# Overlapping the weight preparation and the edge-table transposes with the node projection loop, plus earlier x loads

A Trainium2 kernel in raw Bass, reviewed for correctness before it was run.

## The reference

~~~python
import numpy as np
import jax
import jax.numpy as jnp
def _softmax(x, axis=-1):
    return jax.nn.softmax(x, axis=axis)
def _gelu(x):
    return jax.nn.gelu(x, approximate=True)
def _silu(x):
    return jax.nn.silu(x)
def _sigmoid(x):
    return jax.nn.sigmoid(x)
def _layernorm(x, axis=-1, eps=1e-05):
    m = jnp.mean(x, axis=axis, keepdims=True)
    v = jnp.var(x, axis=axis, keepdims=True)
    return (x - m) / jnp.sqrt(v + eps)
def _scatter_add(tgt, idx, src, axis=0):
    return tgt.at[idx].add(src)
def _segment_sum(src, seg, n):
    return jax.ops.segment_sum(src, seg, n)
kernel_name = 'mk_gnn_resnorm_d2_gnn_r8_7746ac'
def setup_inputs(seed: int=0):
    np.random.seed(seed)
    _w = jnp.asarray
    def _rec_inputs():
        import jax
        import jax.numpy as jnp
        _gk = jax.random.key(seed)
        x = -0.0002117 + 1 * jax.random.normal(jax.random.fold_in(_gk, 1), (12500, 256), jnp.float32)
        src = jax.random.randint(jax.random.fold_in(_gk, 2), (200000,), 0, 12500, jnp.int32)
        dst = jax.random.randint(jax.random.fold_in(_gk, 3), (200000,), 0, 12500, jnp.int32)
        _o = jnp.argsort(dst, stable=True)
        src = src[_o]
        dst = dst[_o]
        return (x, src, dst)
    x, src, dst = _rec_inputs()
    def _L0_gnn_setup():
        import jax, jax.numpy as jnp
        import numpy as np
        N, D_DIM, K, R = (12500, 256, 4, 16)
        E_RAND = 200000
        ETA, LAM, C = (0.5, 0.1, 0.5)
        key = jax.random.key(seed)
        k1, k2, k3, k4 = jax.random.split(key, 4)
        Z = jax.random.normal(k1, (N, D_DIM), jnp.float32)
        U = jax.random.normal(k2, (K, D_DIM, R), jnp.float32) / np.float32(np.sqrt(D_DIM))
        Dmat = jax.random.normal(k3, (D_DIM, D_DIM), jnp.float32) / np.float32(np.sqrt(D_DIM))
        head_w = jnp.ones((K,), jnp.float32) / K
        rnd = jax.random.randint(k4, (2, E_RAND), 0, N)
        loops = jnp.stack([jnp.arange(N), jnp.arange(N)])
        edge_index = jnp.concatenate([rnd, loops], axis=1)
        return {'Z': Z, 'U': U, 'Dmat': Dmat, 'head_w': head_w, 'edge_index': edge_index}
    _L0_gnn_all = _L0_gnn_setup()
    _L0_gnn_in = {k: v for k, v in _L0_gnn_all.items() if k in ('U', 'Dmat', 'head_w')}
    del _L0_gnn_all
    def _L1_gnn_setup():
        import jax, jax.numpy as jnp
        import numpy as np
        N, IN_CH, HEADS, OUT_CH, E = (6250, 256, 4, 64, 100000)
        key = jax.random.key(seed)
        k1, k2, k3, k4, k5 = jax.random.split(key, 5)
        x = jax.random.normal(k1, (N, IN_CH), dtype=jnp.float32)
        edge_index = jax.random.randint(k2, (2, E), 0, N, dtype=jnp.int64)
        bw = float(np.sqrt(6.0 / (IN_CH + HEADS * OUT_CH)))
        ba = float(np.sqrt(6.0 / (HEADS + OUT_CH)))
        weight = jax.random.uniform(k3, (IN_CH, HEADS * OUT_CH), jnp.float32, -bw, bw)
        attn_l = jax.random.uniform(k4, (HEADS, OUT_CH), jnp.float32, -ba, ba)
        attn_r = jax.random.uniform(k5, (HEADS, OUT_CH), jnp.float32, -ba, ba)
        return {'x': x, 'edge_index': edge_index, 'weight': weight, 'attn_l': attn_l, 'attn_r': attn_r}
    _L1_gnn_all = _L1_gnn_setup()
    _L1_gnn_in = {k: v for k, v in _L1_gnn_all.items() if k in ('weight', 'attn_l', 'attn_r')}
    del _L1_gnn_all
    return {'x': x, 'src': src, 'dst': dst, 'L0_gnn_U': _L0_gnn_in['U'], 'L0_gnn_Dmat': _L0_gnn_in['Dmat'], 'L0_gnn_head_w': _L0_gnn_in['head_w'], 'L1_gnn_weight': _L1_gnn_in['weight'], 'L1_gnn_attn_l': _L1_gnn_in['attn_l'], 'L1_gnn_attn_r': _L1_gnn_in['attn_r']}
def reference(x, src, dst, L0_gnn_U, L0_gnn_Dmat, L0_gnn_head_w, L1_gnn_weight, L1_gnn_attn_l, L1_gnn_attn_r):
    import jax
    import jax.numpy as jnp
    def _L0_gnn_ref(Z, U, Dmat, head_w, edge_index):
        import jax, jax.numpy as jnp
        import numpy as np
        N, D_DIM, K, R = (12500, 256, 4, 16)
        E_RAND = 200000
        ETA, LAM, C = (0.5, 0.1, 0.5)
        src, dst = (edge_index[0], edge_index[1])
        scale = np.float32(np.sqrt(R))
        ZU = jnp.einsum('nd,kdr->knr', Z, U)
        zs = ZU[:, src, :]
        zd = ZU[:, dst, :]
        logits = (zs * zd).sum(-1) / scale
        seg_max = jax.vmap(lambda l: jax.ops.segment_max(l, dst, num_segments=N))(logits)
        exp_l = jnp.exp(logits - seg_max[:, dst])
        seg_sum = jax.vmap(lambda e: jax.ops.segment_sum(e, dst, num_segments=N))(exp_l)
        alpha = exp_l / (seg_sum[:, dst] + 1e-16)
        weighted = alpha[..., None] * zs
        agg = jax.vmap(lambda w_: jax.ops.segment_sum(w_, dst, num_segments=N))(weighted)
        w = jax.nn.softmax(head_w)
        ssa = jnp.einsum('k,knr,kdr->nd', w, agg, U)
        Z_half = (1.0 - C) * Z + C * ssa
        DZ = Z_half @ Dmat.T
        residual = Z_half - DZ @ Dmat
        grad_step = Z_half + ETA * (residual @ Dmat)
        return jax.nn.relu(grad_step - ETA * LAM)
    def _L1_gnn_ref(x, edge_index, weight, attn_l, attn_r):
        import jax, jax.numpy as jnp
        import numpy as np
        N, IN_CH, HEADS, OUT_CH, E = (6250, 256, 4, 64, 100000)
        heads, out_ch = attn_l.shape
        n = x.shape[0]
        xt = jnp.matmul(x, weight).reshape(-1, heads, out_ch)
        row, col = (edge_index[0], edge_index[1])
        alpha_l = jnp.einsum('ehd,hd->eh', xt[row], attn_l)
        alpha_r = jnp.einsum('ehd,hd->eh', xt[col], attn_r)
        alpha = jax.nn.softmax(jax.nn.leaky_relu(alpha_l + alpha_r, 0.01), axis=1)
        tmp = jnp.einsum('nh,nhd->nd', alpha[:n], xt[col[:n]])
        out = jnp.broadcast_to(tmp[:, None, :], (n, heads, out_ch))
        return out.reshape(n, heads * out_ch)
    edge_index = jnp.stack([src, dst])
    x = _layernorm(x + _L0_gnn_ref(x, L0_gnn_U, L0_gnn_Dmat, L0_gnn_head_w, edge_index), axis=-1)
    x = _layernorm(x + _L1_gnn_ref(x, edge_index, L1_gnn_weight, L1_gnn_attn_l, L1_gnn_attn_r), axis=-1)
    return x
_drawn_inputs = setup_inputs
def setup_inputs(seed=0):
    import zlib
    import numpy as np
    out = dict(_drawn_inputs(seed))
    spreads = {'L0_gnn_head_w': (0.25, 0.6)}
    factors = {'L0_gnn_U': 2.913}
    for name, (base, spread) in spreads.items():
        noise = np.random.default_rng([zlib.crc32(name.encode()), seed]).standard_normal(out[name].shape)
        drawn = base * np.exp(spread * noise) if base else spread * noise
        out[name] = jnp.asarray(drawn.astype(out[name].dtype))
    for name, factor in factors.items():
        out[name] = (out[name] * factor).astype(out[name].dtype)
    return out
~~~

## The kernel before

This version passed the check below.

Parts that the change does not touch are left out, as marked.

~~~python
from contextlib import ExitStack
import numpy as np
import concourse.bass as bass
from concourse import mybir
from concourse.alu_op_type import AluOpType as ALU
F32 = mybir.dt.float32
I32 = mybir.dt.int32
BF16 = mybir.dt.bfloat16
ACT = mybir.ActivationFunctionType
AX_X = mybir.AxisListType.X
P = 128
N = 12500
E = 200000
D = 256
DC = D // P
K, R = 4, 16
KR = K * R
H, O = 4, 64
HO = H * O
NT = -(-N // P)
ET = -(-E // P)
LASTN = N - (NT - 1) * P
B = 32
S = -(-(ET + NT) // P) * P
SG = S // P
NB = S // B
G = 8
NG = B // G
Q = 4
NSPARE = 4
ZP = 3
AW = KR + K
XW = HO + H
WW = XW + H
NEG = -1e30
PAD = P * (NT + 2)
ETA, LAM, EPS = 0.5, 0.1, 1e-5
T7 = 7
NG7 = NT // T7
DENSE_FIRST = 3
assert NT % (2 * T7) == 0 and S % (2 * B) == 0 and ET + NT <= S and E % P in (0, 64)
def spread(ap, axis, n):
    shape = list(ap.shape)
    shape[axis] = n
    return ap.broadcast_to(shape)
class Count:
    def __init__(self):
        self.base, self.n, self.i, self.per = 0, 0, None, 0
    def loop(self, i, per):
        self.base, self.n, self.i, self.per = self.base + self.n, 0, i, per
    def end(self, trips):
        assert self.n == self.per, (self.n, self.per)
        self.base, self.n, self.i, self.per = self.base + self.per * trips, 0, None, 0
# ... lines 54 to 56 left out
def program(nc, x, src, dst, u, dmat, head_w, weight, attn_l, attn_r, out):
    ctx = ExitStack()
    with ctx:
        def sb(name, shape, dt=F32):
            return ctx.enter_context(nc.sbuf_tensor(name, shape, dt))
        def sem(name):
            return ctx.enter_context(nc.semaphore(name))
        dst_rows = nc.dram_tensor("dst_rows", (S, P), I32).ap()
        src_rows = nc.dram_tensor("src_rows", (S, P), I32).ap()
        reset_rows = nc.dram_tensor("reset_rows", (S, P), F32).ap()
        z_table = nc.dram_tensor("z_table", (NT * P, KR), F32).ap()
        xT_store = nc.dram_tensor("xT_store", (NT, P, D), F32).ap()
        xt_table = nc.dram_tensor("xt_table", (NT * P, XW), F32).ap()
        al_table = nc.dram_tensor("al_table", (NT * P, H), F32).ap()
# ... lines 71 to 154 left out
            assert xat[0] <= 2 * T7 * D
            return a
        prod = xpart(G * KR).rearrange("p (j c) -> p j c", j=G)
        fwd0, fwd, rev0, rev, xexp, eexp = [xpart(P) for _ in range(6)]
        xTb_flat = xTb[:, :, :, :].rearrange("p h t d -> p (h t d)")
        state = xTb_flat[:, 0:AW * (B + 1)].rearrange("p (c j) -> p c j", c=AW)
        yat = AW * (B + 1)
        resets = xTb_flat[:, yat:yat + 2 * (P + 1)].rearrange("p (h e) -> p h e", h=2)
        yat += 2 * (P + 1)
        logits = xTb_flat[:, yat:yat + 2 * P].rearrange("p (h q) -> p h q", h=2)
        dm = sb("dm", [P, DC, D])
        ur = sb("ur", [P, DC, K, R])
        wx = sb("wx", [P, DC, WW])
        attn = sb("attn", [1, 2 * HO])
        hw = sb("hw", [1, 3, K])
        hsum = sb("hsum", [1, 3])
        gs = sb("gs", [P, DC, D])
        mz = sb("mz", [P, DC, D])
        w3 = sb("w3", [KR, D])
        wtmp = gs
        rec = sb("rec", [P, 2, T7, K])
        agn = sb("agn", [P, 2, T7, KR])
        lastcol = sb("lastcol", [P, SG + 1])
        aT = [sslot[0:KR, 0:T7 * P].bitcast(F32), tspace[0:KR, 0:T7 * P].bitcast(F32)]
        stats = sb("stats", [P, T7, 6])
# ... lines 180 to 186 left out
        psum = [ctx.enter_context(nc.psum_tensor(f"bank{i}", [P, 512], F32)) for i in range(8)]
# ... lines 188 to 236 left out
        FULL = E // P
        HALF = E - FULL * P
        G12 = (SG - 1) * P
        def rows_of(table, t, n):
            return table[bass.ds(t * P, n * P), :].rearrange("(t p) c -> p t c", p=P)
        block = ctx.enter_context(nc.Block())
        @block.sync
        def _(sp):
# ... lines 245 to 249 left out
            for c in range(DC):
                sp.dma_start(ur[:, c, :, :], u[:, c * P:(c + 1) * P, :].rearrange("k p r -> p k r")).then_inc(u_in, 16)
            def load_x(buf, g, signal):
                if type(g) is int and g == NG7 - 1:
                    sp.dma_start(xin[:, buf, 0:T7 - 1, :], rows_of(x, g * T7, T7 - 1)).then_inc(signal[buf], 16)
# ... lines 255 to 261 left out
            sp.dma_start(src_rows.rearrange("(g p) e -> p g e", p=P), src_sb[:, :, :]).then_inc(rows_out, 16)
            sp.dma_start(dm[:, :, :], dmat.rearrange("(c p) d -> p c d", p=P)).then_inc(weights_in, 16)
            sp.dma_start(wx[:, :, 0:HO], weight.rearrange("(c p) d -> p c d", p=P)).then_inc(weights_in, 16)
            sp.dma_start(attn[0:1, 0:HO], attn_r.rearrange("(a h) o -> a (h o)", a=1)).then_inc(weights_in, 16)
            sp.dma_start(attn[0:1, HO:2 * HO], attn_l.rearrange("(a h) o -> a (h o)", a=1)).then_inc(weights_in, 16)
            sp.dma_start(hw[0:1, 0, :], head_w.rearrange("(a h) -> a h", a=1)).then_inc(weights_in, 16)
            def dense_out(i, h):
                g = 2 * i + h
                sp.wait_ge(zu_copied, g + 1)
                sp.dma_start(rows_of(z_table, g * T7, T7), zf[:, bass.ds(g * T7, T7), :]).then_inc(z_out, 16)
                sp.dma_start(xT_store[bass.ds(g * T7, T7), :, :].rearrange("t p d -> p t d"), xTb[:, h, :, :]).then_inc(xT_out[h], 16)
            with nc.sync.Fori(0, NG7 // 2 - 2) as i:
                for h in range(2):
                    dense_out(i, h)
                    load_x(h, 2 * i + h + 2, x_in)
            for h in range(2):
                dense_out(NG7 // 2 - 2, h)
                load_x(h, NG7 - 2 + h, x_in)
            for h in range(2):
                dense_out(NG7 // 2 - 1, h)
            sp.wait_ge(reset_ready, 1)
            sp.dma_start(reset_rows.rearrange("(g p) e -> p g e", p=P), cont[:, :, :]).then_inc(resets_out, 16)
            sp.wait_ge(resets_out, 16)
            def load_resets(b, h):
                sp.dma_start(resets[:, h, 0:P], spread(reset_rows[bass.ds(b * B, B), :].rearrange("j (a e) -> j a e", a=1), 1, K)
                             ).then_inc(resets_in[h], 16)
            for h in range(2):
                sp.wait_ge(xT_out[h], 16 * (NG7 // 2))
            for b in range(2):
                load_resets(b, b)
# ... lines 292 to 332 left out
            g = NG7 - 1
            sp.dma_start(rows_of(out, g * T7, T7 - 1), x1[:, g * T7:NT - 1, :]).then_inc(out_sent[1], 16)
            sp.dma_start(out[N - LASTN:N, :], x1[0:LASTN, NT - 1, :]).then_inc(out_sent[1], 16)
            sp.wait_ge(out_sent[0], 16 * (NG7 // 2))
            sp.wait_ge(out_sent[1], 16 * (NG7 // 2 + 1))
            sp.wait_ge(z_out, 16 * NG7)
        @block.gpsimd
        def _(pool):
            nc.gpsimd.iota(iota_i[:, :], [[1, P]], base=0, channel_multiplier=0).then_inc(iotas, 1)
            nc.gpsimd.iota(stepno_i[:, :], [[P, SG]], base=0, channel_multiplier=1).then_inc(iotas, 1)
            pool.wait_ge(iotas, 2)
            nc.gpsimd.iota(arow, [[0, S // NSPARE], [1, NSPARE]], base=NT + 1, channel_multiplier=0).then_inc(iotas, 1)
            pool.wait_ge(walk_ready, 1)
            pool.wait_ge(rows_out, 32)
            for table, tile in ((dst_rows, dst_step), (src_rows, src_step)):
# ... lines 348 to 367 left out
            def normalise_sums(g, h):
                nc.gpsimd.tensor_tensor(agn[:, h, :, :].rearrange("p t (k r) -> p t k r", r=R),
                                        acc[:, bass.ds(g * T7, T7), 0:KR].rearrange("p t (k r) -> p t k r", r=R),
                                        spread(rec[:, h, :, :].rearrange("p t (k a) -> p t k a", a=1), 3, R), ALU.mult).then_inc(agn_ready, 1)
            def keep_rows(g, h):
                pool.wait_ge(x1_ready, (g + 1) * T7)
# ... lines 374 to 399 left out
        def _(dve):
            vn = Count()
            PERIOD_STEPS = 3 + 10 + 3
            V = nc.vector
            V.memset(dst_sb[:, SG - 1, :], PAD)
            V.memset(src_sb[:, SG - 1, :], 0).then_inc(pads_set, 1)
            V.memset(ones[:, :], 1.0).then_inc(v_step, 1)
            vn.next()
            V.memset(relu_bias[:, :], -ETA * LAM)
# ... lines 409 to 420 left out
            V.tensor_scalar(pno[:, 1:2], stepno[:, 0:1], 1.0, None, ALU.add)
            V.tensor_scalar(pno[:, 2:3], stepno[:, 0:1], float(P - 1), None, ALU.subtract).then_inc(v_step, 1)
            dve.wait_ge(v_step, vn.next())
            V.tensor_scalar(ident[:, :], iota_row[:, :], pno[:, 0:1], None, ALU.is_equal)
            V.tensor_scalar(ident_b[:, :], iota_row[:, :], pno[:, 0:1], None, ALU.is_equal)
            V.tensor_scalar(shift[:, :], iota_row[:, :], pno[:, 1:2], None, ALU.is_equal)
            V.tensor_scalar(corner[:, :], iota_row[:, :], pno[:, 2:3], None, ALU.is_equal).then_inc(consts, 1)
            dve.wait_ge(consts, 1)
            dve.wait_ge(edges_in, 96)
            V.tensor_scalar(lastt_i[:, :], dst_sb[:, :, P - 1], 7, None, ALU.arith_shift_right).then_inc(v_step, 1)
            dve.wait_ge(v_step, vn.next())
            V.tensor_tensor(lastt[:, :], lastt_i[:, :], stepno[:, :], ALU.add).then_inc(v_step, 1)
            dve.wait_ge(v_step, vn.next())
            for g in range(SG):
# ... lines 435 to 441 left out
            dve.wait_ge(v_step, vn.next())
            for g in range(SG):
                V.tensor_scalar(junk[:, :], ulast[:, :], stepno[:, g:g + 1], 0.0, ALU.is_lt, ALU.add,
                                accum_out=istep[:, g:g + 1]).then_inc(v_step, 1)
                dve.wait_ge(v_step, vn.next())
            V.tensor_copy(istep_i[:, :], istep[:, :]).then_inc(walk_ready, 1)
            V.tensor_tensor(tstep[:, :], stepno[:, :], istep[:, :], ALU.subtract).then_inc(v_step, 1)
            dve.wait_ge(v_step, vn.next())
            V.tensor_scalar(tstep[:, :], tstep[:, :], float(NT), None, ALU.min).then_inc(v_step, 1)
            dve.wait_ge(v_step, vn.next())
            V.tensor_scalar(tneg[:, :], tstep[:, :], -float(P), None, ALU.mult).then_inc(v_step, 1)
            dve.wait_ge(v_step, vn.next())
            dve.wait_ge(tiles_gathered, 32 * SG)
            for g in range(SG):
                last = V.tensor_scalar(dloc[:, g, :], dst_step[:, g, :], tneg[:, g:g + 1], None, ALU.add)
            last.then_inc(v_step, 1)
            dve.wait_ge(v_step, vn.next())
            V.memset(lastcol[:, 0:1], 0.0)
            V.tensor_copy(lastcol[:, 1:SG + 1], dloc[:, :, P - 1]).then_inc(dloc_ready, 1)
            V.tensor_copy(srcf[:, :, :], src_step[:, :, :]).then_inc(dloc_ready, 1)
            dve.wait_ge(dloc_ready, 2)
            V.tensor_scalar(okrow[:, :, :], dloc[:, :, :], 0.0, None, ALU.is_ge).then_inc(v_step, 1)
            dve.wait_ge(v_step, vn.next())
            V.scalar_tensor_tensor(okrow[:, :, :], dloc[:, :, :], float(P - 1), okrow[:, :, :], ALU.is_le, ALU.mult).then_inc(v_step, 1)
            dve.wait_ge(v_step, vn.next())
            dve.wait_ge(plast_ready, 1)
            V.tensor_copy(plast[:, :], psum[7][:, 0:SG]).then_inc(tab_read, 1)
            dve.wait_ge(tab_read, 1)
            V.tensor_tensor(cont[:, :, 1:P], dloc[:, :, 1:P], dloc[:, :, 0:P - 1], ALU.is_equal)
            V.tensor_tensor(cont[:, :, 0], dloc[:, :, 0], plast[:, :], ALU.is_equal).then_inc(v_step, 1)
            dve.wait_ge(v_step, vn.next())
            V.tensor_tensor(cont[:, :, :], cont[:, :, :], okrow[:, :, :], ALU.mult).then_inc(v_step, 1)
            dve.wait_ge(v_step, vn.next())
            V.tensor_scalar(cont[:, :, :], cont[:, :, :], 1.0, -NEG, ALU.subtract, ALU.mult).then_inc(reset_ready, 1)
            for n, table in enumerate((dslot, sslot, trow)):
                dve.wait_ge(tab_ps, n + 1)
                w = 1 if table is trow else P
                for g in range(0, SG, 4):
                    m = min(4, SG - g) * P
                    last = V.tensor_copy(table[0:w, g * P:g * P + m], psum[4 + g // 4][0:w, 0:m])
                last.then_inc(tab_read, 1)
            dve.wait_ge(tab_read, 4)
            V.memset(keeprow[0:1, 0:1], 0.0)
            V.tensor_tensor(keeprow[0:1, 1:S], trow[0:1, 1:S], trow[0:1, 0:S - 1], ALU.is_equal).then_inc(keeprow_ready, 1)
            for n in range(0, S, 512):
                m = min(512, S - n)
                dve.wait_ge(bcast_ready, 5 + n // 512)
                last = V.tensor_copy(keep[:, n:n + m], psum[4 + n // 512][:, 0:m])
            last.then_inc(tab_read, 1)
            dve.wait_ge(iotas, 3)
            V.tensor_copy(spare, arow)
# ... lines 493 to 496 left out
            dve.wait_ge(v_step, vn.next())
            V.tensor_tensor(other, other, here, ALU.subtract).then_inc(v_step, 1)
            dve.wait_ge(v_step, vn.next())
            V.tensor_tensor(other, other, stays[:, :, 1:B], ALU.mult).then_inc(v_step, 1)
            dve.wait_ge(v_step, vn.next())
            V.tensor_tensor(here, here, other, ALU.add).then_inc(v_step, 1)
            dve.wait_ge(v_step, vn.next())
            V.tensor_copy(arow, arowf).then_inc(tab_read, 1)
            for b in range(2):
                V.tensor_copy(sidx[:, b, :], sslot[:, b * B:(b + 1) * B]).then_inc(idx_ready, 1)
            V.tensor_copy(okrow[:, 0, :], dst_sb[:, 0, :])
            V.tensor_copy(okrow[:, 1, :], src_sb[:, 0, :]).then_inc(tab_read, 1)
            dve.wait_ge(tab_ps, 4)
            V.tensor_copy(dst1[:, :], psum[4][:, 0:P])
            V.tensor_copy(src1[:, :], psum[4][:, P:2 * P]).then_inc(tab_read, 1)
            dve.wait_ge(weights_in, 16 * 5)
            V.tensor_reduce(hsum[0:1, 0:1], hw[0:1, 0, :], AX_X, ALU.max).then_inc(v_step, 1)
            dve.wait_ge(v_step, vn.next())
            V.tensor_scalar(hw[0:1, 1, :], hw[0:1, 0, :], hsum[0:1, 0:1], None, ALU.subtract).then_inc(prep_read, 1)
            dve.wait_ge(prep_exp, 1)
            V.tensor_reduce(hsum[0:1, 1:2], hw[0:1, 2, :], AX_X, ALU.add).then_inc(v_step, 1)
            dve.wait_ge(v_step, vn.next())
            V.reciprocal(hsum[0:1, 2:3], hsum[0:1, 1:2]).then_inc(v_step, 1)
            dve.wait_ge(v_step, vn.next())
            V.tensor_scalar(hw[0:1, 1, :], hw[0:1, 2, :], hsum[0:1, 2:3], None, ALU.mult).then_inc(prep_read, 1)
            dve.wait_ge(prep_ps, 1)
            dve.wait_ge(zu_copied, NG7)
            V.tensor_copy(gs[:, :, :].rearrange("p c d -> p (c d)"), psum[4][:, :]).then_inc(prep_read, 1)
            V.tensor_tensor(ur[:, :, :, :].rearrange("p c k r -> p k c r"), ur[:, :, :, :].rearrange("p c k r -> p k c r"),
                            spread(spread(psum[5][:, 0:K].rearrange("p (k a b) -> p k a b", a=1, b=1), 2, DC), 3, R), ALU.mult).then_inc(prep_read, 1)
            dve.wait_ge(prep_ps, 2)
            V.tensor_tensor(mz[:, :, :].rearrange("p c d -> p (c d)"), dm[:, :, :].rearrange("p c d -> p (c d)"), psum[6][:, :], ALU.subtract).then_inc(v_step, 1)
            dve.wait_ge(v_step, vn.next())
            V.tensor_scalar(mz[:, :, :], mz[:, :, :], 0.5 * ETA, None, ALU.mult).then_inc(v_step, 1)
            dve.wait_ge(v_step, vn.next())
            for c in range(DC):
                blk = mz[:, c, c * P:(c + 1) * P]
                last = V.scalar_tensor_tensor(blk, ident[:, :], 0.5, blk, ALU.mult, ALU.add)
            last.then_inc(prep_read, 1)
            wv = wx[:, :, 0:HO].rearrange("p c (h o) -> p c h o", h=H)
            for n in range(2):
                V.tensor_tensor(wtmp[:, :, :].rearrange("p c (h o) -> p c h o", h=H), wv,
                                spread(psum[7][:, n * HO:(n + 1) * HO].rearrange("p (a h o) -> p a h o", a=1, h=H), 1, DC),
                                ALU.mult).then_inc(v_step, 1)
                dve.wait_ge(v_step, vn.next())
                V.tensor_reduce(wx[:, :, HO + n * H:HO + (n + 1) * H], wtmp[:, :, :].rearrange("p c (h o) -> p c h o", h=H),
                                AX_X, ALU.add).then_inc(v_step, 1)
                dve.wait_ge(v_step, vn.next())
            dve.wait_ge(prep_ps, 3)
            V.tensor_copy(w3[:, :], psum[4][0:KR, 0:D]).then_inc(prep_read, 1)
            dve.wait_ge(tab_read, 8)
            dve.wait_ge(resets_out, 16)
            dve.wait_ge(prep_read, 6)
            V.memset(sums[:, :, 0], 0.0)
            V.memset(keepf[:, :, 0], 0.0).then_inc(v_step, 1)
            dve.wait_ge(v_step, vn.next())
            dve.wait_ge(z_out, 16 * NG7)
            for h in range(2):
                dve.wait_ge(xT_out[h], 16 * (NG7 // 2))
            V.memset(resets[:, :, P:P + 1], 0.0).then_inc(v_step, 1)
            dve.wait_ge(v_step, vn.next())
            for s in range(2):
                for half in range(2):
                    ts = slice(half * NT // 2, (half + 1) * NT // 2)
                    dve.wait_ge(z_parts, 2 * s + half + 1)
                    to = zf[:, ts, :] if s == 0 else z3[:, ts, ZP - 1, :]
                    V.tensor_tensor(to, zf[:, ts, :], z3[:, ts, s, :], ALU.subtract).then_inc(z_rest, 1)
            def copy_indices(b, h):
                V.tensor_copy(didx[:, h, :], dslot[:, bass.ds(b * B, B)]).then_inc(v_step, 1)
# ... lines 566 to 572 left out
            def head_products(b, h, g, uses):
                dve.wait_ge(zd_ready, NG * b + g + 1)
                dve.wait_ge(gathered[h][g], 16 * G * uses)
                V.tensor_tensor(prod[:, :, :], zs[:, h, g * G:(g + 1) * G, 0:KR],
                                zd_ps[g % 2][:, :].rearrange("p (j c) -> p j c", j=G), ALU.mult).then_inc(zd_used, 1)
                dve.wait_ge(zd_used, NG * b + g + 1)
                last = V.tensor_reduce(logits[:, h, g * G * K:(g + 1) * G * K], prod[:, :, :].rearrange("p j (k r) -> p (j k) r", r=R),
# ... lines 580 to 589 left out
            def scan_steps(b, first, last=False):
# ... lines 591 to 600 left out
                V.tensor_tensor_scan(state.rearrange("p c j -> p (c j)"), keepf.rearrange("p c j -> p (c j)"),
                                     sums.rearrange("p c j -> p (c j)"), 0.0, ALU.mult, ALU.add).then_inc(scan_done, 1)
                if not last:
                    dve.wait_ge(scan_done, b + 1)
                    V.tensor_copy(sums[:, :, 0], state[:, :, B]).then_inc(v_step, 1)
                    dve.wait_ge(v_step, vn.next())
            def period(b, h, uses, reused=True, more_idx=True, more=True):
# ... lines 608 to 619 left out
                dve.wait_ge(lt_ready, b + 1)
                V.tensor_tensor_scan(fwd0, rs[:, 0:P], mid_ps[:, 0:P], NEG, ALU.add, ALU.max).then_inc(ends_ready, 1)
                if more:
                    copy_indices(b + 1, 1 - h)
# ... lines 624 to 628 left out
                V.tensor_tensor(rmin[0:1, :], rows[0:1, 1, :], rows[0:1, 2, :], ALU.min)
                V.tensor_tensor(rnext[0:1, 0:P - K], rows[0:1, 1, 0:P - K], rows[0:1, 2, K:P], ALU.add).then_inc(v_step, 1)
                dve.wait_ge(v_step, vn.next())
                for k in range(K):
# ... lines 633 to 638 left out
                dve.wait_ge(v_step, vn.next())
                V.tensor_tensor_scan(fwd, rs[:, 0:P], mid_ps[:, 0:P], ccol[:, :], ALU.add, ALU.max).then_inc(v_step, 1)
                dve.wait_ge(v_step, vn.next())
                V.tensor_tensor_scan(rev0[:, ::-1], rs_rev, fwd[:, ::-1], NEG, ALU.add, ALU.max).then_inc(heads_ready, 1)
                next_onehot(2)
                dve.wait_ge(heads_row, b + 1)
# ... lines 645 to 648 left out
                dve.wait_ge(v_step, vn.next())
                V.tensor_tensor(backx[0:1, 0:P - K], back[0:1, K:P], rows[0:1, 2, K:P], ALU.add).then_inc(back_ready, 1)
                V.tensor_tensor(ratio[0:1, 0, :], carry[0:1, 0:K], rows[0:1, 2, 0:K], ALU.add).then_inc(v_step, 1)
                next_onehot(3)
                dve.wait_ge(v_step, vn.next())
# ... lines 654 to 656 left out
                dve.wait_ge(v_step, vn.next())
                V.tensor_tensor_scan(rev[:, ::-1], rs_rev, fwd[:, ::-1], dcol[:, :], ALU.add, ALU.max).then_inc(v_step, 1)
                dve.wait_ge(v_step, vn.next())
                V.tensor_tensor(xexp, mid_ps[:, 0:P], rev, ALU.subtract).then_inc(x_ready, 1)
                if not first:
                    scan_steps(b - 1, type(b) is int and b == 1)
                dve.wait_ge(et_ready, b + 1)
                V.tensor_copy(zs[:, h, :, KR:AW], mid_ps[:, 0:P].rearrange("p (j k) -> p j k", k=K)).then_inc(v_step, 1)
                dve.wait_ge(v_step, vn.next())
                for g in range(NG):
# ... lines 667 to 756 left out
            def attend_group(i, h, first=False):
# ... lines 758 to 761 left out
                dve.wait_ge(xg_in[h], 16 * T7 * (i + 1))
                V.tensor_tensor(z, algat[:, h, :, :], xto[:, h, :, HO:XW], ALU.add).then_inc(v_step, 1)
                dve.wait_ge(v_step, vn.next())
                V.scalar_tensor_tensor(z, z, 0.01, z, ALU.mult, ALU.max).then_inc(v_step, 1)
                dve.wait_ge(v_step, vn.next())
                V.tensor_reduce(lmax[:, :, 0:1], z, AX_X, ALU.max).then_inc(v_step, 1)
                dve.wait_ge(v_step, vn.next())
                V.tensor_tensor(z, z, spread(lmax[:, :, 0:1], 2, H), ALU.subtract).then_inc(lg_ready, 1)
                if not first:
                    norm_bias(1 - h, g - 1, rstd2_ready, nb2_ready)
                dve.wait_ge(lg_exp, g + 1)
                V.tensor_reduce(lmax[:, :, 0:1], z, AX_X, ALU.add).then_inc(v_step, 1)
                dve.wait_ge(v_step, vn.next())
                V.reciprocal(lmax[:, :, 1:2], lmax[:, :, 0:1]).then_inc(v_step, 1)
                dve.wait_ge(v_step, vn.next())
                V.tensor_tensor(z, z, spread(lmax[:, :, 1:2], 2, H), ALU.mult).then_inc(v_step, 1)
                dve.wait_ge(v_step, vn.next())
                V.tensor_tensor(rowsg, rowsg, spread(z.rearrange("p t (h a) -> p t h a", a=1), 3, O), ALU.mult).then_inc(v_step, 1)
                dve.wait_ge(v_step, vn.next())
                V.tensor_reduce(tmp[:, :, :], rowsg.rearrange("p t h o -> p t o h"), AX_X, ALU.add).then_inc(xg_used, 1)
                dve.wait_ge(xg_used, g + 1)
                y = x1[:, bass.ds(g * T7, T7), :]
                V.tensor_tensor(y.rearrange("p t (h o) -> p t h o", h=H), y.rearrange("p t (h o) -> p t h o", h=H),
                                spread(tmp[:, :, :].rearrange("p t (a o) -> p t a o", a=1), 2, H), ALU.add).then_inc(v_step, 1)
                dve.wait_ge(v_step, vn.next())
                V.nop(nofuse=True)
# ... lines 788 to 807 left out
        def _(pe):
            T = nc.tensor
# ... lines 810 to 819 left out
            def transpose_x(h, t, r):
                for c in range(DC):
                    last = T.transpose(psum[r][:, c * P:(c + 1) * P], xin[:, h, t, c * P:(c + 1) * P], ident[:, :])
                last.then_inc(xt_ps, 1)
            def project(i, first, last_one):
                for m in range(2 * T7):
                    h, t, r = m // T7, m % T7, m % 2
                    n = 2 * T7 * i + m
                    if m + 1 < 2 * T7:
                        if m + 1 == T7:
                            pe.wait_ge(x_in[1], 16 * (i + 1) + (16 if last_one else 0))
                        transpose_x((m + 1) // T7, (m + 1) % T7, (m + 1) % 2)
                    elif not last_one:
                        pe.wait_ge(x_in[0], 16 * (i + 2))
                        transpose_x(0, 0, 0)
                    if t == 0 and not first:
                        pe.wait_ge(zu_copied, 2 * i + h - 1)
                    pe.wait_ge(xt_copied, n + 1)
                    for c in range(DC):
                        last = T.matmul(psum[2 + h][:, t * KR:(t + 1) * KR], xTb[:, h, t, c * P:(c + 1) * P],
                                        ur[:, c, :, :].rearrange("p k r -> p (k r)"), start=(c == 0), stop=(c == DC - 1))
                    if t == T7 - 1:
                        last.then_inc(zu_ps, 1)
            pe.wait_ge(consts, 1)
            pe.wait_ge(u_in, 16 * DC)
            pe.wait_ge(x_in[0], 16)
            transpose_x(0, 0, 0)
            project(0, True, False)
            with nc.tensor.Fori(1, NG7 // 2 - 1) as i:
                project(i, False, False)
            project(NG7 // 2 - 1, False, True)
            pe.wait_ge(dloc_ready, 2)
            T.matmul(psum[7][:, 0:SG], shift[:, :], lastcol[:, 1:SG + 1], start=True, stop=False)
            T.matmul(psum[7][:, 0:SG], corner[:, :], lastcol[:, 0:SG], start=False, stop=True).then_inc(plast_ready, 1)
            for n, table in enumerate((dloc, srcf)):
                pe.wait_ge(tab_read, n + 1)
                for g in range(SG):
                    last = T.transpose(psum[4 + g // 4][:, (g % 4) * P:(g % 4 + 1) * P], table[:, g, :], ident[:, :])
                last.then_inc(tab_ps, 1)
            pe.wait_ge(tab_read, 3)
            for g in range(SG):
                last = T.matmul(psum[4 + g // 4][0:1, (g % 4) * P:(g % 4 + 1) * P], tstep[:, g:g + 1], ident[:, :], start=True, stop=True)
            last.then_inc(tab_ps, 1)
            pe.wait_ge(keeprow_ready, 1)
            for n in range(0, S, 512):
                m = min(512, S - n)
                T.matmul(psum[4 + n // 512][:, 0:m], ones[0:1, :], keeprow[0:1, n:n + m], start=True, stop=True).then_inc(bcast_ready, 1)
            pe.wait_ge(tab_read, 7)
            T.transpose(psum[4][:, 0:P], okrow[:, 0, :], ident[:, :])
            T.transpose(psum[4][:, P:2 * P], okrow[:, 1, :], ident[:, :]).then_inc(tab_ps, 1)
            pe.wait_ge(weights_in, 16 * 5)
            pe.wait_ge(tab_read, 8)
            T.matmul(psum[7][:, :], ones[0:1, :], attn[0:1, :], start=True, stop=True)
            for a in range(DC):
                for c in range(DC):
                    T.matmul(psum[4][:, a * D:(a + 1) * D], dm[:, c, a * P:(a + 1) * P], dm[:, c, :], start=(c == 0), stop=(c == DC - 1))
            pe.wait_ge(prep_read, 2)
            T.matmul(psum[5][:, 0:K], ones[0:1, :], hw[0:1, 1, :], start=True, stop=True).then_inc(prep_ps, 1)
            pe.wait_ge(prep_read, 3)
            for a in range(DC):
                for c in range(DC):
                    last = T.matmul(psum[6][:, a * D:(a + 1) * D], gs[:, c, a * P:(a + 1) * P], dm[:, c, :], start=(c == 0), stop=(c == DC - 1))
            last.then_inc(prep_ps, 1)
            pe.wait_ge(prep_read, 5)
            for c in range(DC):
                last = T.matmul(psum[4][0:KR, 0:D], ur[:, c, :, :].rearrange("p k r -> p (k r)"), mz[:, c, :], start=(c == 0), stop=(c == DC - 1))
            last.then_inc(prep_ps, 1)
            pe.wait_ge(prep_read, 6)
            def transpose_onehots(b, h, g):
                if g >= 2 or not (type(b) is int and b == 0):
                    pe.wait_ge(oneT_ready, NG * b + g - 1)
                pe.wait_ge(onehot_ready, NG * b + g + 1)
                for u in range(G):
                    last = T.transpose(tr_ps[g % 2][:, u * P:(u + 1) * P], onehot[:, h, g * G + u, :], ident_b[:, :])
                last.then_inc(oneT_ps, 1)
            def expand(b, g):
                tiles = steps_of(b, g)
                if g >= 2 or not (type(b) is int and b == 0):
                    pe.wait_ge(zd_used, NG * b + g - 1)
                pe.wait_ge(oneT_ready, NG * b + g + 1)
# ... lines 900 to 915 left out
            def period(b, h, more=True):
# ... lines 917 to 919 left out
                pe.wait_ge(logits_ready, b + 1)
                T.transpose(mid_ps[:, 0:P], logits[:, h, :], ident[:, :]).then_inc(lt_ready, 1)
                pe.wait_ge(ends_ready, b + 1)
                T.matmul(row_ps[0:1, 0:P], fwd0[:, P - 1:P], ident[:, :], start=True, stop=True)
                T.matmul(row_ps[0:1, P:2 * P], inmin[:, :], ident[:, :], start=True, stop=True)
                T.matmul(row_ps[0:1, 2 * P:3 * P], resets[:, h, 0:1], ident[:, :], start=True, stop=True).then_inc(ends_row, 1)
                next_transposes(0)
                pe.wait_ge(carry_ready, b + 1)
                T.matmul(row_ps[:, 384:385], carry[0:1, 0:P], ones[0:1, 0:1], start=True, stop=True).then_inc(carry_col, 1)
                next_transposes(1)
                pe.wait_ge(heads_ready, b + 1)
                T.matmul(row_ps[0:1, 0:P], rev0[:, 0:1], ident[:, :], start=True, stop=True).then_inc(heads_row, 1)
                next_transposes(2)
                pe.wait_ge(back_ready, b + 1)
                T.matmul(row_ps[:, 385:386], backx[0:1, :], ones[0:1, 0:1], start=True, stop=True).then_inc(back_col, 1)
                next_transposes(3)
                pe.wait_ge(e_ready, b + 1)
                T.transpose(mid_ps[:, 0:P], eexp, ident[:, :]).then_inc(et_ready, 1)
                pe.wait_ge(ratio_ready, b + 1)
                T.matmul(row_ps[:, 386:386 + K], ones[0:1, :], ratio[0:1, 1, :], start=True, stop=True).then_inc(scale_ready, 1)
                if more:
                    expand(b + 1, 0)
# ... lines 942 to 961 left out
            def dense_tile(g, h, t, first):
# ... lines 963 to 969 left out
                if t % 4 == 0:
                    pe.wait_ge(aT_ready, 2 * g + t // 4 + 1)
                T.matmul(ps, aT[h][:, t * P:(t + 1) * P], w3[:, :], start=False, stop=True).then_inc(y_ps, 1)
            def transpose_sums(j, h):
                pe.wait_ge(agn_ready, j + 1)
# ... lines 975 to 1023 left out
        def _(act):
            A = nc.scalar
            def project(i, first):
                for m in range(2 * T7):
                    h, t, r = m // T7, m % T7, m % 2
                    g = 2 * i + h
                    if t == 0 and not first:
                        act.wait_ge(xT_out[h], 16 * i)
                    act.wait_ge(xt_ps, 2 * T7 * i + m + 1)
                    A.activation(xTb[:, h, t, :], psum[r][:, 0:D], ACT.Copy).then_inc(xt_copied, 1)
                    if t == T7 - 1:
                        act.wait_ge(zu_ps, g + 1)
                        A.activation(zf[:, bass.ds(g * T7, T7), :].rearrange("p t c -> p (t c)"), psum[2 + h][:, 0:T7 * KR],
                                     ACT.Copy).then_inc(zu_copied, 1)
            project(0, True)
            with nc.scalar.Fori(1, NG7 // 2) as i:
                project(i, False)
            act.wait_ge(prep_read, 1)
            A.activation(hw[0:1, 2, :], hw[0:1, 1, :], ACT.Exp).then_inc(prep_exp, 1)
            for s in range(2):
                for half in range(2):
                    ts = slice(half * NT // 2, (half + 1) * NT // 2)
                    if s == 1:
                        act.wait_ge(z_rest, half + 1)
                    else:
                        act.wait_ge(zu_copied, NG7)
                    A.activation(z3[:, ts, s, :], zf[:, ts, :], ACT.Copy).then_inc(z_parts, 1)
            def store_states(b, g):
                _, tiles = nc.values_load_multi_w_load_instructions(
                    arow[0:1, bass.ds(b * B + g * G, G)], engines=[mybir.EngineType.Activation], min_val=0, max_val=NT + NSPARE,
                    skip_runtime_bounds_check_because="the vector engine has clamped the node tile")
                if g == 0:
# ... lines 1056 to 1079 left out
            def period(b, h, more=True):
# ... lines 1081 to 1105 left out
                if not first:
                    store_states(b - 1, 0)
                    store_states(b - 1, 1)
            act.wait_ge(tab_read, 8)
            for g in range(NG):
                copy_onehots(0, 0, g)
# ... lines 1112 to 1176 left out
_INS = ["x", "src", "dst", "L0_gnn_U", "L0_gnn_Dmat", "L0_gnn_head_w", "L1_gnn_weight", "L1_gnn_attn_l", "L1_gnn_attn_r"]
def kernel(**inputs):
# ... lines 1179 to 1182 left out
    for name in _INS:
        a = np.ascontiguousarray(inputs[name])
        arrays[f"in_{name}"] = a
        args.append(nc.dram_tensor(f"in_{name}", a.shape, mybir.dt.from_np(a.dtype), kind="ExternalInput").ap())
    out = nc.dram_tensor("out_0", (N, D), F32, kind="ExternalOutput").ap()
# ... lines 1188 to 1191 left out
~~~

## The change

The node projection loop leaves PSUM banks 4 to 7 idle, and the weight preparation used to wait until that loop had finished. The change splits the projection into separate `project` calls on the tensor engine and puts the preparation matmuls and the edge-table transposes between them. The vector and scalar engines get their parts of that work earlier to match. The head-weighted copy of `ur` gets its own tile `wur`, because the projection still needs the plain `ur`. The x loads are now issued once the transposes have released their buffer, without waiting for the projected group to be stored.

~~~diff
--- before.py
+++ after.py
@@ -37,9 +37,9 @@
 ETA, LAM, EPS = 0.5, 0.1, 1e-5
 T7 = 7
 NG7 = NT // T7
 DENSE_FIRST = 3
-assert NT % (2 * T7) == 0 and S % (2 * B) == 0 and ET + NT <= S and E % P in (0, 64)
+assert NG7 // 2 == 7 and NT % (2 * T7) == 0 and S % (2 * B) == 0 and ET + NT <= S and E % P in (0, 64)
 def spread(ap, axis, n):
     shape = list(ap.shape)
     shape[axis] = n
     return ap.broadcast_to(shape)
@@ -163,8 +163,9 @@
         yat += 2 * (P + 1)
         logits = xTb_flat[:, yat:yat + 2 * P].rearrange("p (h q) -> p h q", h=2)
         dm = sb("dm", [P, DC, D])
         ur = sb("ur", [P, DC, K, R])
+        wur = sb("wur", [P, DC, K, R])
         wx = sb("wx", [P, DC, WW])
         attn = sb("attn", [1, 2 * HO])
         hw = sb("hw", [1, 3, K])
         hsum = sb("hsum", [1, 3])
@@ -271,13 +272,15 @@
                 sp.dma_start(rows_of(z_table, g * T7, T7), zf[:, bass.ds(g * T7, T7), :]).then_inc(z_out, 16)
                 sp.dma_start(xT_store[bass.ds(g * T7, T7), :, :].rearrange("t p d -> p t d"), xTb[:, h, :, :]).then_inc(xT_out[h], 16)
             with nc.sync.Fori(0, NG7 // 2 - 2) as i:
                 for h in range(2):
+                    sp.wait_ge(xt_ps, T7 * (2 * i + h + 1))
+                    load_x(h, 2 * i + h + 2, x_in)
                     dense_out(i, h)
-                    load_x(h, 2 * i + h + 2, x_in)
             for h in range(2):
+                sp.wait_ge(xt_ps, T7 * (NG7 - 3 + h))
+                load_x(h, NG7 - 2 + h, x_in)
                 dense_out(NG7 // 2 - 2, h)
-                load_x(h, NG7 - 2 + h, x_in)
             for h in range(2):
                 dense_out(NG7 // 2 - 1, h)
             sp.wait_ge(reset_ready, 1)
             sp.dma_start(reset_rows.rearrange("(g p) e -> p g e", p=P), cont[:, :, :]).then_inc(resets_out, 16)
@@ -450,8 +453,22 @@
             V.tensor_scalar(tstep[:, :], tstep[:, :], float(NT), None, ALU.min).then_inc(v_step, 1)
             dve.wait_ge(v_step, vn.next())
             V.tensor_scalar(tneg[:, :], tstep[:, :], -float(P), None, ALU.mult).then_inc(v_step, 1)
             dve.wait_ge(v_step, vn.next())
+            dve.wait_ge(weights_in, 16 * 5)
+            V.tensor_reduce(hsum[0:1, 0:1], hw[0:1, 0, :], AX_X, ALU.max).then_inc(v_step, 1)
+            dve.wait_ge(v_step, vn.next())
+            V.tensor_scalar(hw[0:1, 1, :], hw[0:1, 0, :], hsum[0:1, 0:1], None, ALU.subtract).then_inc(prep_read, 1)
+            dve.wait_ge(prep_exp, 1)
+            V.tensor_reduce(hsum[0:1, 1:2], hw[0:1, 2, :], AX_X, ALU.add).then_inc(v_step, 1)
+            dve.wait_ge(v_step, vn.next())
+            V.reciprocal(hsum[0:1, 2:3], hsum[0:1, 1:2]).then_inc(v_step, 1)
+            dve.wait_ge(v_step, vn.next())
+            V.tensor_scalar(hw[0:1, 1, :], hw[0:1, 2, :], hsum[0:1, 2:3], None, ALU.mult).then_inc(prep_read, 1)
+            dve.wait_ge(prep_ps, 1)
+            V.tensor_copy(gs[:, :, :].rearrange("p c d -> p (c d)"), psum[4][:, :]).then_inc(prep_read, 1)
+            V.tensor_tensor(wur[:, :, :, :].rearrange("p c k r -> p k c r"), ur[:, :, :, :].rearrange("p c k r -> p k c r"),
+                            spread(spread(psum[5][:, 0:K].rearrange("p (k a b) -> p k a b", a=1, b=1), 2, DC), 3, R), ALU.mult).then_inc(prep_read, 1)
             dve.wait_ge(tiles_gathered, 32 * SG)
             for g in range(SG):
                 last = V.tensor_scalar(dloc[:, g, :], dst_step[:, g, :], tneg[:, g:g + 1], None, ALU.add)
             last.then_inc(v_step, 1)
@@ -463,8 +480,28 @@
             V.tensor_scalar(okrow[:, :, :], dloc[:, :, :], 0.0, None, ALU.is_ge).then_inc(v_step, 1)
             dve.wait_ge(v_step, vn.next())
             V.scalar_tensor_tensor(okrow[:, :, :], dloc[:, :, :], float(P - 1), okrow[:, :, :], ALU.is_le, ALU.mult).then_inc(v_step, 1)
             dve.wait_ge(v_step, vn.next())
+            dve.wait_ge(prep_ps, 2)
+            V.tensor_tensor(mz[:, :, :].rearrange("p c d -> p (c d)"), dm[:, :, :].rearrange("p c d -> p (c d)"), psum[6][:, :], ALU.subtract).then_inc(v_step, 1)
+            dve.wait_ge(v_step, vn.next())
+            V.tensor_scalar(mz[:, :, :], mz[:, :, :], 0.5 * ETA, None, ALU.mult).then_inc(v_step, 1)
+            dve.wait_ge(v_step, vn.next())
+            for c in range(DC):
+                blk = mz[:, c, c * P:(c + 1) * P]
+                last = V.scalar_tensor_tensor(blk, ident[:, :], 0.5, blk, ALU.mult, ALU.add)
+            last.then_inc(prep_read, 1)
+            wv = wx[:, :, 0:HO].rearrange("p c (h o) -> p c h o", h=H)
+            for n in range(2):
+                V.tensor_tensor(wtmp[:, :, :].rearrange("p c (h o) -> p c h o", h=H), wv,
+                                spread(psum[7][:, n * HO:(n + 1) * HO].rearrange("p (a h o) -> p a h o", a=1, h=H), 1, DC),
+                                ALU.mult).then_inc(v_step, 1)
+                dve.wait_ge(v_step, vn.next())
+                V.tensor_reduce(wx[:, :, HO + n * H:HO + (n + 1) * H], wtmp[:, :, :].rearrange("p c (h o) -> p c h o", h=H),
+                                AX_X, ALU.add).then_inc(v_step, 1)
+                dve.wait_ge(v_step, vn.next())
+            dve.wait_ge(prep_ps, 3)
+            V.tensor_copy(w3[:, :], psum[4][0:KR, 0:D]).then_inc(prep_read, 1)
             dve.wait_ge(plast_ready, 1)
             V.tensor_copy(plast[:, :], psum[7][:, 0:SG]).then_inc(tab_read, 1)
             dve.wait_ge(tab_read, 1)
             V.tensor_tensor(cont[:, :, 1:P], dloc[:, :, 1:P], dloc[:, :, 0:P - 1], ALU.is_equal)
@@ -508,47 +545,13 @@
             V.tensor_copy(okrow[:, 1, :], src_sb[:, 0, :]).then_inc(tab_read, 1)
             dve.wait_ge(tab_ps, 4)
             V.tensor_copy(dst1[:, :], psum[4][:, 0:P])
             V.tensor_copy(src1[:, :], psum[4][:, P:2 * P]).then_inc(tab_read, 1)
-            dve.wait_ge(weights_in, 16 * 5)
-            V.tensor_reduce(hsum[0:1, 0:1], hw[0:1, 0, :], AX_X, ALU.max).then_inc(v_step, 1)
-            dve.wait_ge(v_step, vn.next())
-            V.tensor_scalar(hw[0:1, 1, :], hw[0:1, 0, :], hsum[0:1, 0:1], None, ALU.subtract).then_inc(prep_read, 1)
-            dve.wait_ge(prep_exp, 1)
-            V.tensor_reduce(hsum[0:1, 1:2], hw[0:1, 2, :], AX_X, ALU.add).then_inc(v_step, 1)
-            dve.wait_ge(v_step, vn.next())
-            V.reciprocal(hsum[0:1, 2:3], hsum[0:1, 1:2]).then_inc(v_step, 1)
-            dve.wait_ge(v_step, vn.next())
-            V.tensor_scalar(hw[0:1, 1, :], hw[0:1, 2, :], hsum[0:1, 2:3], None, ALU.mult).then_inc(prep_read, 1)
-            dve.wait_ge(prep_ps, 1)
-            dve.wait_ge(zu_copied, NG7)
-            V.tensor_copy(gs[:, :, :].rearrange("p c d -> p (c d)"), psum[4][:, :]).then_inc(prep_read, 1)
-            V.tensor_tensor(ur[:, :, :, :].rearrange("p c k r -> p k c r"), ur[:, :, :, :].rearrange("p c k r -> p k c r"),
-                            spread(spread(psum[5][:, 0:K].rearrange("p (k a b) -> p k a b", a=1, b=1), 2, DC), 3, R), ALU.mult).then_inc(prep_read, 1)
-            dve.wait_ge(prep_ps, 2)
-            V.tensor_tensor(mz[:, :, :].rearrange("p c d -> p (c d)"), dm[:, :, :].rearrange("p c d -> p (c d)"), psum[6][:, :], ALU.subtract).then_inc(v_step, 1)
-            dve.wait_ge(v_step, vn.next())
-            V.tensor_scalar(mz[:, :, :], mz[:, :, :], 0.5 * ETA, None, ALU.mult).then_inc(v_step, 1)
-            dve.wait_ge(v_step, vn.next())
-            for c in range(DC):
-                blk = mz[:, c, c * P:(c + 1) * P]
-                last = V.scalar_tensor_tensor(blk, ident[:, :], 0.5, blk, ALU.mult, ALU.add)
-            last.then_inc(prep_read, 1)
-            wv = wx[:, :, 0:HO].rearrange("p c (h o) -> p c h o", h=H)
-            for n in range(2):
-                V.tensor_tensor(wtmp[:, :, :].rearrange("p c (h o) -> p c h o", h=H), wv,
-                                spread(psum[7][:, n * HO:(n + 1) * HO].rearrange("p (a h o) -> p a h o", a=1, h=H), 1, DC),
-                                ALU.mult).then_inc(v_step, 1)
-                dve.wait_ge(v_step, vn.next())
-                V.tensor_reduce(wx[:, :, HO + n * H:HO + (n + 1) * H], wtmp[:, :, :].rearrange("p c (h o) -> p c h o", h=H),
-                                AX_X, ALU.add).then_inc(v_step, 1)
-                dve.wait_ge(v_step, vn.next())
-            dve.wait_ge(prep_ps, 3)
-            V.tensor_copy(w3[:, :], psum[4][0:KR, 0:D]).then_inc(prep_read, 1)
             dve.wait_ge(tab_read, 8)
             dve.wait_ge(resets_out, 16)
             dve.wait_ge(prep_read, 6)
             V.memset(sums[:, :, 0], 0.0)
+            dve.wait_ge(zu_ps, NG7)
             V.memset(keepf[:, :, 0], 0.0).then_inc(v_step, 1)
             dve.wait_ge(v_step, vn.next())
             dve.wait_ge(z_out, 16 * NG7)
             for h in range(2):
@@ -844,19 +847,42 @@
             pe.wait_ge(u_in, 16 * DC)
             pe.wait_ge(x_in[0], 16)
             transpose_x(0, 0, 0)
             project(0, True, False)
-            with nc.tensor.Fori(1, NG7 // 2 - 1) as i:
+            with nc.tensor.Fori(1, 3) as i:
                 project(i, False, False)
-            project(NG7 // 2 - 1, False, True)
-            pe.wait_ge(dloc_ready, 2)
-            T.matmul(psum[7][:, 0:SG], shift[:, :], lastcol[:, 1:SG + 1], start=True, stop=False)
-            T.matmul(psum[7][:, 0:SG], corner[:, :], lastcol[:, 0:SG], start=False, stop=True).then_inc(plast_ready, 1)
-            for n, table in enumerate((dloc, srcf)):
+            pe.wait_ge(weights_in, 16 * 5)
+            pe.wait_ge(walk_ready, 1)
+            T.matmul(psum[7][:, :], ones[0:1, :], attn[0:1, :], start=True, stop=True)
+            for a in range(DC):
+                for c in range(DC):
+                    T.matmul(psum[4][:, a * D:(a + 1) * D], dm[:, c, a * P:(a + 1) * P], dm[:, c, :], start=(c == 0), stop=(c == DC - 1))
+            pe.wait_ge(prep_read, 2)
+            T.matmul(psum[5][:, 0:K], ones[0:1, :], hw[0:1, 1, :], start=True, stop=True).then_inc(prep_ps, 1)
+            project(3, False, False)
+            pe.wait_ge(prep_read, 3)
+            for a in range(DC):
+                for c in range(DC):
+                    last = T.matmul(psum[6][:, a * D:(a + 1) * D], gs[:, c, a * P:(a + 1) * P], dm[:, c, :], start=(c == 0), stop=(c == DC - 1))
+            last.then_inc(prep_ps, 1)
+            project(4, False, False)
+            pe.wait_ge(prep_read, 5)
+            for c in range(DC):
+                last = T.matmul(psum[4][0:KR, 0:D], ur[:, c, :, :].rearrange("p k r -> p (k r)"), mz[:, c, :], start=(c == 0), stop=(c == DC - 1))
+            last.then_inc(prep_ps, 1)
+            pe.wait_ge(prep_read, 6)
+            def transpose_table(n, table):
                 pe.wait_ge(tab_read, n + 1)
                 for g in range(SG):
                     last = T.transpose(psum[4 + g // 4][:, (g % 4) * P:(g % 4 + 1) * P], table[:, g, :], ident[:, :])
                 last.then_inc(tab_ps, 1)
+            pe.wait_ge(dloc_ready, 2)
+            T.matmul(psum[7][:, 0:SG], shift[:, :], lastcol[:, 1:SG + 1], start=True, stop=False)
+            T.matmul(psum[7][:, 0:SG], corner[:, :], lastcol[:, 0:SG], start=False, stop=True).then_inc(plast_ready, 1)
+            transpose_table(0, dloc)
+            project(5, False, False)
+            transpose_table(1, srcf)
+            project(6, False, True)
             pe.wait_ge(tab_read, 3)
             for g in range(SG):
                 last = T.matmul(psum[4 + g // 4][0:1, (g % 4) * P:(g % 4 + 1) * P], tstep[:, g:g + 1], ident[:, :], start=True, stop=True)
             last.then_inc(tab_ps, 1)
@@ -866,26 +892,8 @@
                 T.matmul(psum[4 + n // 512][:, 0:m], ones[0:1, :], keeprow[0:1, n:n + m], start=True, stop=True).then_inc(bcast_ready, 1)
             pe.wait_ge(tab_read, 7)
             T.transpose(psum[4][:, 0:P], okrow[:, 0, :], ident[:, :])
             T.transpose(psum[4][:, P:2 * P], okrow[:, 1, :], ident[:, :]).then_inc(tab_ps, 1)
-            pe.wait_ge(weights_in, 16 * 5)
-            pe.wait_ge(tab_read, 8)
-            T.matmul(psum[7][:, :], ones[0:1, :], attn[0:1, :], start=True, stop=True)
-            for a in range(DC):
-                for c in range(DC):
-                    T.matmul(psum[4][:, a * D:(a + 1) * D], dm[:, c, a * P:(a + 1) * P], dm[:, c, :], start=(c == 0), stop=(c == DC - 1))
-            pe.wait_ge(prep_read, 2)
-            T.matmul(psum[5][:, 0:K], ones[0:1, :], hw[0:1, 1, :], start=True, stop=True).then_inc(prep_ps, 1)
-            pe.wait_ge(prep_read, 3)
-            for a in range(DC):
-                for c in range(DC):
-                    last = T.matmul(psum[6][:, a * D:(a + 1) * D], gs[:, c, a * P:(a + 1) * P], dm[:, c, :], start=(c == 0), stop=(c == DC - 1))
-            last.then_inc(prep_ps, 1)
-            pe.wait_ge(prep_read, 5)
-            for c in range(DC):
-                last = T.matmul(psum[4][0:KR, 0:D], ur[:, c, :, :].rearrange("p k r -> p (k r)"), mz[:, c, :], start=(c == 0), stop=(c == DC - 1))
-            last.then_inc(prep_ps, 1)
-            pe.wait_ge(prep_read, 6)
             def transpose_onehots(b, h, g):
                 if g >= 2 or not (type(b) is int and b == 0):
                     pe.wait_ge(oneT_ready, NG * b + g - 1)
                 pe.wait_ge(onehot_ready, NG * b + g + 1)
@@ -1035,12 +1043,14 @@
                         act.wait_ge(zu_ps, g + 1)
                         A.activation(zf[:, bass.ds(g * T7, T7), :].rearrange("p t c -> p (t c)"), psum[2 + h][:, 0:T7 * KR],
                                      ACT.Copy).then_inc(zu_copied, 1)
             project(0, True)
-            with nc.scalar.Fori(1, NG7 // 2) as i:
+            with nc.scalar.Fori(1, 3) as i:
                 project(i, False)
             act.wait_ge(prep_read, 1)
             A.activation(hw[0:1, 2, :], hw[0:1, 1, :], ACT.Exp).then_inc(prep_exp, 1)
+            with nc.scalar.Fori(3, NG7 // 2) as i:
+                project(i, False)
             for s in range(2):
                 for half in range(2):
                     ts = slice(half * NT // 2, (half + 1) * NT // 2)
                     if s == 1:
~~~

## The check

The check is the build for the chip, then a run in the instruction-level simulator with its race detector on. The run must end, and the outputs must be finite and agree with the reference within bounds. The ways it can end:

A. it passes
B. a data race: two accesses to the same memory (SBUF, PSUM or DRAM) that nothing orders, a PSUM bank conflict among them
C. a semaphore race: a wait that different increments can meet, or an increment or clear that is not ordered with a wait and can change what the wait sees
D. deadlock or hang: instructions wait on each other for ever, whether the build finds the cycle, the simulator stops, or the run times out
E. NaN or inf turns up in an output or on the way
F. wrong values: finite, but they differ from the reference by more than the check allows
G. a read of memory that was never written or still holds another tile's data, or an access out of bounds
H. the build refuses the kernel: no space, an operand or instruction that the hardware rules do not allow, or a check of the builder such as low-precision accumulation
I. the chip stops the program with an error

## The review, before the run

Constants used below: NT = 98, NG7 = 14, NG7 // 2 = 7, S = 1664, SG = 13.

**Head weights (least trusted place).** The old vector code scaled `ur` in place by `psum[5][:, 0:K]`, which holds softmax(head_w) broadcast over partitions. The tensor engine then formed w3 from the scaled `ur`. Projections 3 to 6 now run after this scaling, so `ur` must stay plain, and the product goes to `V.tensor_tensor(wur[:, :, :, :]...`.

The w3 matmul still reads `T.matmul(psum[4][0:KR, 0:D], ur[:, c, :, :].rearrange("p k r -> p (k r)"), mz[:, c, :], ...)`. `wur` is a new name, and no line of the diff reads it. No other visible code applies the head weights. So `w3` holds Uᵀ·mz without w.

In the reference, `ssa` is the w-weighted sum over four heads, with w summing to 1 and each weight near 0.25. Here each head enters with weight 1, so the term is about four times too large. U is scaled by 2.913, so the correct `ssa` has a spread near 1, comparable with Z, and here it is about 4. The layer norms do not cancel this, because x and the relu argument mix both terms. The result is finite and far off.

**x buffers.** SP waits `xt_ps` ≥ `T7 * (2 * i + h + 1)` before overwriting `xin[h]`. Group 2i+h holds exactly the transposes up to that count. The unrolled pair uses 7·(11+h), which is right for groups 11 and 12 by count and frees groups 10 and 11. Each `x_in[h]` increment is issued only after PE passed its previous wait on that semaphore. The last wait is 16·7+16 = 128, matching six loads plus two DMAs. Safe.

**Trip counts.** PE runs 0, Fori 1–2, then 3, 4, 5, 6. ACT runs 0, Fori 1–2, the Exp, then Fori 3–6. Both cover seven pairs.

**Cycles.**
- PE stops after project(2) for `prep_read` 2. That needs the DVE subtraction and ACT's Exp, and ACT reaches the Exp after its own project(2).
- `prep_ps` 2 needs project(3) and `prep_read` 3, which DVE gives before it waits.
- `prep_ps` 3 needs project(4) and `prep_read` 5.
- `plast_ready` follows `prep_read` 6, which DVE signals before waiting for it.
- SP's `xt_ps` waits are met no later than the `zu_copied` waits that follow. No cycle found.

**PSUM banks 4–7.**
- The first writes wait for `walk_ready`, signalled after the walk's reads.
- `psum[4]` is rewritten for w3 after `prep_read` 5, past the gs copy.
- `psum[7]` (attn) is rewritten after `prep_read` 6, past both wx products.
- `transpose_table(0, dloc)` waits for `tab_read` 1, past the plast copy.
- ACT and the projection stay on banks 0–3.

**Removed waits.**
- PE no longer waits for `tab_read` 8. The first one-hot transposes wait for `onehot_ready`, which DVE can signal only after dst1/src1 are copied.
- DVE no longer waits for `zu_copied` NG7. `z_out` at 16·14 and `z_parts` cover it before the one-hot stage.
- `keepf` has the new `zu_ps` wait. `sums` precedes it, but `tab_ps` 4 already follows project(6) on PE.

**DVE counters.** Every moved `v_step` increment keeps its `vn.next()`. `prep_read` still steps 1 to 6 in the same order. `gs` is reused as `wtmp` only after `prep_ps` 2.

**Residual doubt.** `cont`, `dslot` and `sslot` are now written while projections 5 and 6 run. If a hidden alias put one of them in `xin`, that would race. The visible `xpart` layout does not suggest it. `wur` adds 2 KiB per partition, and the SBUF total is not visible.

Chances: A 1%, B 5%, C 1%, D 2%, E 1%, F 85%, G 1%, H 3%, I 1%.

Forecast: F

## The result

The version gave wrong values.

~~~text
output 0 (12500, 256): relative error 5.429e-01 (under 2e-2 is asked for); farthest at (6618, 133): 2.716323137283325 for -0.6480160355567932
~~~

## The repair

A later version passed the same check. Against the failing version:

~~~diff
--- before.py
+++ after.py
@@ -861,19 +861,19 @@
             project(3, False, False)
             pe.wait_ge(prep_read, 3)
             for a in range(DC):
                 for c in range(DC):
                     last = T.matmul(psum[6][:, a * D:(a + 1) * D], gs[:, c, a * P:(a + 1) * P], dm[:, c, :], start=(c == 0), stop=(c == DC - 1))
             last.then_inc(prep_ps, 1)
             project(4, False, False)
             pe.wait_ge(prep_read, 5)
             for c in range(DC):
-                last = T.matmul(psum[4][0:KR, 0:D], ur[:, c, :, :].rearrange("p k r -> p (k r)"), mz[:, c, :], start=(c == 0), stop=(c == DC - 1))
+                last = T.matmul(psum[4][0:KR, 0:D], wur[:, c, :, :].rearrange("p k r -> p (k r)"), mz[:, c, :], start=(c == 0), stop=(c == DC - 1))
             last.then_inc(prep_ps, 1)
             pe.wait_ge(prep_read, 6)
             def transpose_table(n, table):
                 pe.wait_ge(tab_read, n + 1)
                 for g in range(SG):
                     last = T.transpose(psum[4 + g // 4][:, (g % 4) * P:(g % 4 + 1) * P], table[:, g, :], ident[:, :])
                 last.then_inc(tab_ps, 1)
             pe.wait_ge(dloc_ready, 2)
             T.matmul(psum[7][:, 0:SG], shift[:, :], lastcol[:, 1:SG + 1], start=True, stop=False)
~~~

## Why

**The fault.** In the passing version the vector engine scaled `ur` in place by `psum[5][:, 0:K]`, the softmax of the head weights spread over all partitions. The tensor engine then built `w3` from that scaled tile. The name `ur` stood for the plain projection weights before that instruction and for the head-weighted ones after it.

The change lets the scaling start once `prep_ps` reaches 1, which the tensor engine signals just before `project(3, False, False)`. That projection and the later ones still need plain weights in `T.matmul(psum[2 + h]..., ur[:, c, :, :]...`. The product therefore goes to a new tile, `V.tensor_tensor(wur[:, :, :, :].rearrange("p c k r -> p k c r"), ur[...`. The one consumer that needed the scaled value was moved with its old operand:

`last = T.matmul(psum[4][0:KR, 0:D], ur[:, c, :, :].rearrange("p k r -> p (k r)"), mz[:, c, :], ...)`

So `wur` is computed and no changed line reads it. `w3`, copied from `psum[4][0:KR, 0:D]`, becomes Uᵀ·mz with no head weights.

**The arithmetic.** The correct row block of `w3` for head k carries a factor w_k. `head_w` is drawn as 0.25·exp(0.6·noise), so its four values should differ by only a few tenths and each softmax weight should be roughly 0.25. Without the factor every head enters with weight 1, and the aggregated term that `T.matmul(ps, aT[h][:, t * P:(t + 1) * P], w3[:, :], start=False, stop=True)` adds is about four times too large.

The x part of the sum is untouched. The mix of the two parts that reaches the relu and the layer norms is therefore wrong, and a normalisation cannot rescale one addend alone. Everything stays finite, which fits the reported relative error of 5.429e-01 against a bound of 2e-2.

Nothing else in the check could object. In the lines shown, `ur` is only read after its load, and `wur` is only written. The bad matmul waits for `prep_read` 5, so its operands are initialised and ordered. No access is unordered or out of bounds; the value is simply the wrong one.

**The repair.** Its single changed line replaces `ur` by `wur` in the `w3` matmul. No wait had to be added. `prep_read` counts the head subtraction, the head weights, the `gs` copy, the `wur` product and the `mz` diagonal as 1 to 5, so `pe.wait_ge(prep_read, 5)` already covers the write of `wur`. This cures the cause and does not hide it.

The repaired version passed with the rest of the reordering unchanged. The split projection loop, the earlier x loads, the earlier Exp, the shared use of banks 4 to 7 and the dropped `tab_read` and `zu_copied` waits therefore had nothing to do with the failure.

**Not settled.** The figure 5.429e-01 and the worst element at (6618, 133) were not derived from the inputs; a large finite error is consistent with the missing weights, and no closer match was worked out.

## On a chip

A chip should do the same harm: the build accepted the kernel and the reported failure is of values alone, so it should finish normally and return outputs in which the head weights have no effect. This rests on the code and the simulator results; no chip run is shown.

## The review in hindsight

The forecast was right. The deciding step was to list the readers of the new tile: "`wur` is a new name, and no line of the diff reads it", set beside the `w3` matmul that still names `ur`. The size estimate then closed the escape that the layer norms might absorb the error, by noting that x and the aggregated term are added before them.

Three statements need correcting. On the x buffers it says 7·(11+h) "is right for groups 11 and 12 by count and frees groups 10 and 11". With seven transposes per group, 77 completes groups 0 to 10 and 84 completes groups 0 to 11. Those waits free groups 10 and 11, so that groups 12 and 13 can be loaded. The review also says that `wur` adds 2 KiB per partition; `[P, DC, K, R]` in float32 is 2·4·16·4 = 512 bytes. And "Projections 3 to 6 now run after this scaling" overstates the order: the tensor engine waits for the scaling only through `pe.wait_ge(prep_read, 5)`, after `project(4, False, False)`, so projections 3 and 4 may run beside it. The conclusions were unaffected.

The doubts left over, a hidden alias with `xin` and the SBUF total, did not bite: the repaired version keeps both as they were and passed.

## What to carry to other kernels

When a change turns an in-place update into a write to a new tile, list every reader of the old tile and decide for each whether it wants the old value or the new. A tile that is written and never read is one visible sign of a missed reader. Semaphores and a race detector need not show it: here the stale operand was initialised and properly ordered, and it took reading the code or the comparison with the reference to find it.
